# A change to a kernel

A Trainium2 kernel in Tile for eight cores. Each change is traced through the code before it is run; then its result is given, and at the end why.

## The inputs

From the reference program:

~~~python
kernel_name = 'mk_conv_seq_d1_conv_nchw256_8f67ee'
_drawn_inputs = setup_float32
def setup_float32(seed: int = 0):
    np.random.seed(seed)
    _w = jnp.asarray
    def _rec_inputs():
        import jax
        import jax.numpy as jnp
        _gk = jax.random.key(0)
        x = 7.22e-05 + 1 * jax.random.normal(jax.random.fold_in(_gk, 1), (32, 256, 32, 32), jnp.float32)
        return x
    x = _rec_inputs()
    def _L0_conv_setup():
        import jax, jax.numpy as jnp
        import numpy as np
        GROUPS = 8
        EPS = 1e-05
        def _group_norm(x, w, b):
            B, C, H, W = x.shape
            xr = x.reshape(B, GROUPS, C // GROUPS, H, W)
            mean = xr.mean(axis=(2, 3, 4), keepdims=True)
            var = xr.var(axis=(2, 3, 4), keepdims=True)
            h = (xr - mean) * jax.lax.rsqrt(var + EPS)
            h = h.reshape(B, C, H, W)
            return h * w[None, :, None, None] + b[None, :, None, None]
        key = jax.random.key(0)
        ks = jax.random.split(key, 4)
        B, C, H, W = (32, 256, 32, 32)
        x = jax.random.normal(ks[0], (B, C, H, W), dtype=jnp.float32)
        norm_w = jnp.ones((C,), dtype=jnp.float32)
        norm_b = jnp.zeros((C,), dtype=jnp.float32)
        qkv_w = jax.random.normal(ks[1], (3 * C, C), dtype=jnp.float32) * (1.0 / np.sqrt(C))
        qkv_b = jnp.zeros((3 * C,), dtype=jnp.float32)
        proj_w = jax.random.normal(ks[2], (C, C), dtype=jnp.float32) * (1.0 / np.sqrt(C))
        proj_b = jnp.zeros((C,), dtype=jnp.float32)
        return {'x': x, 'norm_w': norm_w, 'norm_b': norm_b, 'qkv_w': qkv_w, 'qkv_b': qkv_b, 'proj_w': proj_w, 'proj_b': proj_b}
    _L0_conv_all = _L0_conv_setup()
    _L0_conv_in = {k: v for k, v in _L0_conv_all.items() if k in ('norm_w', 'norm_b', 'qkv_w', 'qkv_b', 'proj_w', 'proj_b', )}
    del _L0_conv_all
    return {
        "x": x,
        "L0_conv_norm_w": _L0_conv_in["norm_w"],
        "L0_conv_norm_b": _L0_conv_in["norm_b"],
        "L0_conv_qkv_w": _L0_conv_in["qkv_w"],
        "L0_conv_qkv_b": _L0_conv_in["qkv_b"],
        "L0_conv_proj_w": _L0_conv_in["proj_w"],
        "L0_conv_proj_b": _L0_conv_in["proj_b"],
    }
def setup_float32(seed=0):
    import zlib
    import numpy as np
    out = dict(_drawn_inputs(seed))
    spreads = {'L0_conv_norm_w': (1.0, 0.2),
     'L0_conv_norm_b': (0.0, 0.1),
     'L0_conv_qkv_b': (0.0, 0.1),
     'L0_conv_proj_b': (0.0, 0.1)}
    factors = {}
    for name, (base, spread) in spreads.items():
        noise = np.random.default_rng([zlib.crc32(name.encode()), seed]).standard_normal(out[name].shape)
        drawn = base * np.exp(spread * noise) if base else spread * noise
        out[name] = jnp.asarray(drawn.astype(out[name].dtype))
    for name, factor in factors.items():
        out[name] = (out[name] * factor).astype(out[name].dtype)
    return out
def setup_inputs():
    return {k: jnp.asarray(v).astype(jnp.bfloat16) for k, v in setup_float32(0).items()}
~~~

## The kernel

This version passes the check below.

~~~python
import itertools
from concourse import mybir
from concourse import bass
from concourse.libnrt import PhysicalAddress, get_dma_mask_from_physical, logical_to_physical_core_id
from concourse.masks import make_identity
BF = mybir.dt.bfloat16
F32 = mybir.dt.float32
ALU = mybir.AluOpType
ACTF = mybir.ActivationFunctionType
ENG = mybir.EngineType
NB = 4
BLOCKS = [(b, q, 512) for b in range(NB - 1) for q in (0, 512)]
BLOCKS += [(NB - 1, q, 256) for q in range(0, 1024, 256)]
NCH = len(BLOCKS)
LN_SAFE = 40.0
def input_shard_spec():
    return {}
def target_of(arm):
    rank = arm.logical % 8
    pa = PhysicalAddress.from_phys(
        logical_to_physical_core_id(arm.logical - rank, arm.node_id_4), node_id=arm.node_id_4
    )
    return rank, pa
def kernel(tc, ins, outs):
    nc = tc.nc
    x = ins["x"].rearrange("b c h w -> b c (h w)")
    out = outs[0].rearrange("b c h w -> b c (h w)")
    with (
        tc.sbuf_pool(name="big", bufs=1) as big,
        tc.sbuf_pool(name="work", bufs=2) as work,
        tc.psum_pool(name="ps", bufs=2) as ps,
        tc.manual_schedule(engines={ENG.PE, ENG.Activation, ENG.DVE, ENG.Pool, ENG.SP}),
    ):
        land = [big.tile([128, 2, 7, nq], BF, name=f"land{n}") for n, (_, _, nq) in enumerate(BLOCKS)]
        xt = [big.tile([128, 2, 1024], BF, name=f"xt{b}") for b in range(NB)]
        wqkv = big.tile([128, 6, 256], BF, name="wqkv")
        wp = big.tile([128, 2, 256], BF, name="wp")
        vrow = big.tile([14, 128], BF, name="vrow")
        nc.scalar.preload_act_table_set("natural_log_exp_and_others")
        for arm in tc.SwitchCoreId([ENG.SP, ENG.Activation], n=128):
            src = x[arm.logical % 8 * NB].rearrange("(h p) n -> p h n", p=128)
            nc.sync.dma_start(out=xt[0][:, 0:1], in_=src[:, 0:1])
            nc.scalar.dma_start(out=xt[0][:, 1:2], in_=src[:, 1:2])
        nc.scalar.dma_start(out=wqkv[:], in_=ins["L0_conv_qkv_w"].rearrange("(t p) c -> p t c", p=128))
        nc.scalar.dma_start(out=wp[:], in_=ins["L0_conv_proj_w"].rearrange("(t p) c -> p t c", p=128))
        r0 = 0
        for nm, n in (("L0_conv_norm_w", 2), ("L0_conv_norm_b", 2), ("L0_conv_qkv_b", 6), ("L0_conv_proj_b", 2)):
            nc.sync.dma_start(out=vrow[r0:r0 + n, :], in_=ins[nm].rearrange("(t p) -> t p", p=128))
            r0 += n
        warm = big.tile([128, 512], BF, name="warm")
        nc.vector.memset(warm[:], 0.0)
        ident = big.tile([128, 128], BF, name="ident")
        make_identity(nc, ident[:])
        G = big.tile([128, 128], F32, name="G")
        nc.vector.memset(G[:], 0.0)
        for g in range(4):
            nc.vector.memset(G[32 * g:32 * g + 32, 32 * g:32 * g + 32], 1.0 / 32)
        ones = big.tile([128, 128], BF, name="ones")
        nc.gpsimd.memset(ones[:], 1.0)
        spare = work.tile([128, 8, 512], BF, name="P", tag="P")
        junk = spare[:, 0:2, :].rearrange("p a n -> p (a n)")
        mine = big.tile([128, NCH], F32, name="mine")
        flags = big.tile([128, 7, NCH], F32, name="flags")
        nc.gpsimd.memset(flags[:], 0.0)
        def mm_tile(dt=F32, n=512):
            return ps.tile([128, n], dt, name="mm", tag="mm", bufs=4)
        def sp_tile(dt=F32, n=2 * 512):
            return ps.tile([128, n], dt, name="sp", tag="sp", bufs=2)
        wps = sp_tile(F32, 512)
        def warm_up(k):
            for _ in range(k):
                nc.tensor.matmul(wps[:], lhsT=warm[:, 0:128], rhs=warm[:], start=True, stop=True)
        warm_up(9)
        M32 = big.tile([128, 2, 256], F32, name="M32")
        Mbf = big.tile([128, 2, 256], BF, name="Mbf")
        W32 = big.tile([128, 2, 256], F32, name="W32")
        Wbf = big.tile([128, 2, 256], BF, name="Wbf")
        wpT = big.tile([128, 2, 256], BF, name="wpT")
        vec = big.tile([128, 12], F32, name="vec")
        vecb = big.tile([128, 12], BF, name="vecb")
        cst = big.tile([128, 4], F32, name="cst")
        vt = [big.tile([128, 8, 256], BF, name=f"vt{i}") for i in range(2)]
        state = [dict() for _ in range(NB)]
        late = []
        def flush():
            todo = sorted(late, key=lambda t: t[0])
            late.clear()
            for _, f in todo:
                f()
        def stats_dve(b, h):
            s = state[b]
            if "mv" not in s:
                s["mv"] = work.tile([128, 2, 2], F32, name="mv", tag="mv")
            st = work.tile([128, 2, 6], F32, name="st", tag="st")
            ag = work.tile([128, 2], F32, name="ag", tag="ag")
            for i in range(2):
                nc.vector.bn_stats(st[:, i, :], xt[b][:, h, i * 512:(i + 1) * 512])
            nc.vector.bn_aggr(ag[:], st[:].rearrange("p a s -> p (a s)"))
            nc.vector.tensor_copy(s["mv"][:, 0, h:h + 1], ag[:, 0:1])
            nc.vector.scalar_tensor_tensor(s["mv"][:, 1, h:h + 1], ag[:, 0:1], ag[:, 0:1], ag[:, 1:2],
                                           op0=ALU.mult, op1=ALU.add)
        def stats_act(b, h):
            s = state[b]
            if "mv" not in s:
                s["mv"] = work.tile([128, 2, 2], F32, name="mv", tag="mv")
            nc.scalar.activation(junk, xt[b][:, h, :], ACTF.Identity, scale=1.0 / 1024,
                                 accum_out=s["mv"][:, 0, h:h + 1])
            nc.scalar.activation(junk, xt[b][:, h, :], ACTF.Square, scale=1.0 / 32,
                                 accum_out=s["mv"][:, 1, h:h + 1])
        def group(b):
            s = state[b]
            gps = mm_tile(F32, 4)
            nc.tensor.matmul(gps[:], lhsT=G[:], rhs=s["mv"][:].rearrange("p s h -> p (s h)"), start=True, stop=True)
            v2 = work.tile([128, 2], F32, name="v2", tag="v2")
            r = work.tile([128, 2], F32, name="r", tag="r")
            a = work.tile([128, 2], F32, name="a", tag="a")
            gm = work.tile([128, 2], F32, name="gm", tag="gm")
            mb = work.tile([128, 2], BF, name="mb", tag="mb")
            nc.vector.tensor_copy(gm[:], gps[:, 0:2])
            nc.vector.tensor_mul(v2[:], gm[:], gm[:])
            nc.vector.scalar_tensor_tensor(v2[:], gps[:, 2:4], 1e-5, v2[:], op0=ALU.add, op1=ALU.subtract)
            nc.scalar.activation(v2[:], v2[:], ACTF.Ln)
            nc.scalar.activation(r[:], v2[:], ACTF.Exp, scale=-0.5)
            nc.gpsimd.tensor_copy(mb[:], gm[:])
            nc.gpsimd.tensor_tensor(a[:], r[:], vec[:, 0:2], op=ALU.mult)
            s.update(r=r, a=a, mb=mb)
        def scale_one(b, key, src):
            s = state[b]
            s[key] = dst = work.tile([128, 2, 256], BF, name=key, tag=key)
            if key == "Mb" or b == 0:
                nc.vector.tensor_scalar_mul(dst[:, 0, :], src[:, 0, :], s["r"][:, 0:1])
                if b or key == "Wb":
                    nc.vector.tensor_scalar_mul(dst[:, 1, :], src[:, 1, :], s["r"][:, 1:2])
                else:
                    nc.scalar.activation(dst[:, 1, :], src[:, 1, :], ACTF.Identity, scale=s["r"][:, 1:2])
            else:
                for h in range(2):
                    nc.gpsimd.tensor_scalar_mul(dst[:, h, :], src[:, h, :], s["r"][:, h:h + 1])
        def offset(b, key, w, k):
            s = state[b]
            ups = mm_tile(F32, 2)
            for h in range(2):
                for c in range(2):
                    nc.tensor.matmul(ups[:, h:h + 1], lhsT=s[w][:, c, h * 128:(h + 1) * 128],
                                     rhs=s["mb"][:, c:c + 1], start=(c == 0), stop=(c == 1))
            s[key] = u = work.tile([128, 2], F32, name=key, tag=key, bufs=3)
            nc.vector.tensor_sub(u[:], cst[:, 2 * k:2 * k + 2], ups[:])
            if k == 0:
                nc.vector.tensor_mul(u[:], u[:], s["a"][:])
        def proj_t(b, q, h):
            s = state[b]
            if "t" not in s:
                s["t"] = work.tile([128, 2, 1024], BF, name="t", tag="t")
            p = mm_tile()
            for c in range(2):
                nc.tensor.matmul(p[:], lhsT=s["Mb"][:, c, h * 128:(h + 1) * 128],
                                 rhs=xt[b][:, c, q * 512:(q + 1) * 512], start=(c == 0), stop=(c == 1))
            return p
        def evac_t(b, q, h, p):
            s = state[b]
            dst = s["t"][:, h, q * 512:(q + 1) * 512]
            if h:
                nc.vector.tensor_scalar(dst, p[:], s["a"][:, h:h + 1], s["ut"][:, h:h + 1],
                                        op0=ALU.mult, op1=ALU.add)
            else:
                nc.scalar.activation(dst, p[:], ACTF.Identity, scale=s["a"][:, h:h + 1], bias=s["ut"][:, h:h + 1])
        def proj_v(b, j):
            s = state[b]
            p = mm_tile()
            for jj in range(2):
                for c in range(2):
                    nc.tensor.matmul(p[:, jj * 256:(jj + 1) * 256],
                                     lhsT=xt[b][:, c, (2 * j + jj) * 128:(2 * j + jj + 1) * 128],
                                     rhs=s["Wb"][:, c, :], start=(c == 0), stop=(c == 1))
            dst = vt[b % 2][:, 2 * j:2 * j + 2, :]
            copy = nc.vector.tensor_copy if j % 2 else nc.scalar.copy
            late.append((0, lambda: copy(dst, p[:].rearrange("p (j n) -> p j n", j=2))))
        blk = [dict() for _ in range(NCH)]
        def scores(n):
            b, q0, nq = BLOCKS[n]
            s = state[b]
            P = work.tile([128, 8, nq], BF, name="P", tag="P")
            A = work.tile([128, 2, nq], BF, name="A", tag="A")
            D = work.tile([128, nq], BF, name="D", tag="D")
            blk[n].update(P=P, D=D)
            def add(k):
                if k == 1:
                    nc.vector.tensor_add(A[:], P[:, 0:2, :], P[:, 2:4, :])
                else:
                    nc.vector.tensor_add(A[:], A[:], P[:, 2 * k:2 * k + 2, :])
                if k == 3:
                    nc.vector.tensor_add(D[:], A[:, 0, :], A[:, 1, :])
            g = 1024 // nq
            for k in range(8 // g):
                sp = sp_tile()
                for jj in range(g):
                    j = g * k + jj
                    for c in range(2):
                        nc.tensor.matmul(sp[:, jj * nq:(jj + 1) * nq], lhsT=xt[b][:, c, j * 128:(j + 1) * 128],
                                         rhs=s["t"][:, c, q0:q0 + nq], start=(c == 0), stop=(c == 1))
                flush()
                nc.scalar.activation(P[:, g * k:g * k + g, :], sp[:].rearrange("p (j n) -> p j n", j=g),
                                     ACTF.Exp, scale=1.0 / 16)
                for m in range(g * k // 2, g * (k + 1) // 2):
                    if m:
                        late.append((1, lambda m=m: add(m)))
                yield
        def attend(n, cc):
            b, q0, nq = BLOCKS[n]
            P, D = blk[n]["P"], blk[n]["D"]
            og = work.tile([128, 2, nq], BF, name="og", tag="og", bufs=3)
            rz = work.tile([128, 512], F32, name="rz", tag="rz")
            blk[n]["og"] = og
            def invert(zb):
                ln = work.tile([128, 512], F32, name="ln", tag="ln")
                nc.scalar.activation(ln[:, 0:nq], zb[:, 0:nq], ACTF.Ln)
                nc.scalar.activation(rz[:, 0:nq], ln[:, 0:nq], ACTF.Exp, scale=-1.0)
                late.append((3, lambda: nc.vector.tensor_reduce(
                    mine[:, n:n + 1], ln[:, 0:nq], axis=mybir.AxisListType.X, op=ALU.max, apply_absolute_value=True)))
            def finish(h, p):
                o = work.tile([128, 512], F32, name="o", tag="o")
                nc.vector.tensor_mul(o[:, 0:nq], p[:, 0:nq], rz[:, 0:nq])
                nc.vector.scalar_tensor_tensor(og[:, h, :], o[:, 0:nq], state[b]["uo"][:, h:h + 1],
                                               xt[b][:, h, q0:q0 + nq], op0=ALU.add, op1=ALU.add)
                ship(n, h, cc)
            for h in range(2):
                p = mm_tile()
                for jq in range(2):
                    for j in range(4 * jq, 4 * jq + 4):
                        nc.tensor.matmul(p[:, 0:nq], lhsT=vt[b % 2][:, j, h * 128:(h + 1) * 128], rhs=P[:, j, :],
                                         start=(j == 0), stop=(j == 7))
                    if h == 0 and jq == 1:
                        zb = mm_tile()
                        nc.tensor.matmul(zb[:, 0:nq], lhsT=ones[:], rhs=D[:], start=True, stop=True)
                        late.append((0, lambda zb=zb: invert(zb)))
                    if jq == 1:
                        late.append((2, lambda h=h, p=p: finish(h, p)))
                    yield
        def ship(n, h, cc):
            b, q0, nq = BLOCKS[n]
            og, sem = blk[n]["og"], cc.sems[2 * n + h]
            nc.sync.dma_start(out=out[b, h * 128:(h + 1) * 128, q0:q0 + nq], in_=og[:, h, :])
            for arm in tc.SwitchCoreId([ENG.Pool, ENG.SP], n=128):
                rank, pa = target_of(arm)
                if rank:
                    cc.remote_dma(
                        land[n][:, h, rank - 1], og[:, h, :], remote_sem=sem, pid=pa.pnc, routing_id=pa.rid,
                        dma_engine_mask=get_dma_mask_from_physical(arm.pa.phys, pa.phys),
                    )
                else:
                    if n + h == 0:
                        cc.wait_entry_barrier(synchronizes=[*(t[:] for t in land), flags[:]])
                    tot = 0
                    for r in range(1, 8):
                        src = logical_to_physical_core_id(arm.logical + r, arm.node_id_4)
                        tot += get_dma_mask_from_physical(src, arm.pa.phys).bit_count()
                    cc.wait_inc(sem, tot, acquire=[land[n][:, h]])
                    dst = out.rearrange("(r b) (h p) n -> b h p r n", b=NB, p=128)
                    nc.sync.dma_start(out=dst[b, h, :, 1:8, q0:q0 + nq], in_=land[n][:, h])
        def ship_flags(cc):
            for arm in tc.SwitchCoreId([ENG.Pool], n=128):
                rank, pa = target_of(arm)
                if rank:
                    cc.remote_dma(
                        flags[:, rank - 1], mine[:], remote_sem=cc.sems[2 * NCH], pid=pa.pnc, routing_id=pa.rid,
                        dma_engine_mask=get_dma_mask_from_physical(arm.pa.phys, pa.phys),
                    )
                else:
                    tot = 0
                    for r in range(1, 8):
                        src = logical_to_physical_core_id(arm.logical + r, arm.node_id_4)
                        tot += get_dma_mask_from_physical(src, arm.pa.phys).bit_count()
                    cc.wait_inc(cc.sems[2 * NCH], tot, acquire=[flags[:]])
        def run(*streams):
            todo = [[0, k, g] for k, g in streams]
            while todo:
                st = min(todo, key=lambda t: (t[0] + 0.5) / t[1])
                st[0] += 1
                if next(st[2], "end") == "end" or st[0] == st[1]:
                    for _ in st[2]:
                        pass
                    todo.remove(st)
        with tc.collective(replica_groups=[list(range(8))], shared_outs=[*(t[:] for t in land), flags[:]], sems=2 * NCH + 1) as cc:
            stats_act(0, 0)
            stats_dve(0, 1)
            for b in range(1, NB):
                nc.vector.memset(xt[b][:, 0:2, 0:1], 0.0)
            for arm in tc.SwitchCoreId([ENG.SP], n=128):
                for b in range(1, NB):
                    nc.sync.dma_start(out=xt[b][:], in_=x[arm.logical % 8 * NB + b].rearrange("(h p) n -> p h n", p=128))
            mps = sp_tile(F32, 512)
            for h in range(2):
                for o in range(2):
                    nc.tensor.matmul(mps[:, h * 256:(h + 1) * 256], lhsT=wqkv[:, o, h * 128:(h + 1) * 128],
                                     rhs=wqkv[:, 2 + o, :], start=(o == 0), stop=(o == 1))
            vps = mm_tile(BF, 16)
            nc.tensor.transpose(vps[:, 0:12], vrow[0:12, :], ident[0:12, 0:12])
            nc.vector.tensor_copy(vec[:], vps[:, 0:12])
            nc.gpsimd.tensor_copy(vecb[:], vec[:])
            for h in range(2):
                nc.scalar.activation(M32[:, h, :], mps[:, h * 256:(h + 1) * 256], ACTF.Identity, scale=vec[:, h:h + 1])
            group(0)
            tps = mm_tile(BF)
            for o in range(2):
                for t in range(2):
                    nc.tensor.transpose(tps[:, o * 256 + t * 128:o * 256 + (t + 1) * 128],
                                        wp[:, t, o * 128:(o + 1) * 128], ident[:])
            warm_up(3)
            nc.vector.tensor_copy(Mbf[:], mps[:, 0:512].rearrange("p (h n) -> p h n", h=2))
            scale_one(0, "Mb", M32)
            p00 = proj_t(0, 0, 0)
            p01 = proj_t(0, 0, 1)
            cps = ps.tile([128, 4], F32, name="sp", tag="sp", bufs=2)
            for h in range(2):
                hs = slice(h * 128, (h + 1) * 128)
                for o in range(2):
                    nc.tensor.matmul(cps[:, h:h + 1], lhsT=wqkv[:, 2 + o, hs], rhs=vecb[:, 4 + o:5 + o],
                                     start=(o == 0), stop=False)
                for c in range(2):
                    nc.tensor.matmul(cps[:, h:h + 1], lhsT=Mbf[:, c, hs], rhs=vecb[:, 2 + c:3 + c],
                                     start=False, stop=(c == 1))
            nc.vector.tensor_copy(cst[:, 0:2], cps[:, 0:2])
            offset(0, "ut", "Mb", 0)
            evac_t(0, 0, 0, p00)
            evac_t(0, 0, 1, p01)
            nc.vector.tensor_copy(wpT[:], tps[:].rearrange("p (h n) -> p h n", h=2))
            p10 = proj_t(0, 1, 0)
            p11 = proj_t(0, 1, 1)
            evac_t(0, 1, 0, p10)
            gw = mm_tile()
            for h in range(2):
                for o in range(2):
                    nc.tensor.matmul(gw[:, h * 256:(h + 1) * 256], lhsT=wqkv[:, 4 + o, h * 128:(h + 1) * 128],
                                     rhs=wpT[:, o, :], start=(o == 0), stop=(o == 1))
            for h in range(2):
                nc.vector.tensor_scalar_mul(W32[:, h, :], gw[:, h * 256:(h + 1) * 256], vec[:, h:h + 1])
            scale_one(0, "Wb", W32)
            evac_t(0, 1, 1, p11)
            nc.vector.tensor_copy(Wbf[:], gw[:].rearrange("p (h n) -> p h n", h=2))
            def const_v():
                cps = mm_tile(F32, 2)
                for h in range(2):
                    hs = slice(h * 128, (h + 1) * 128)
                    for o in range(2):
                        nc.tensor.matmul(cps[:, h:h + 1], lhsT=wpT[:, o, hs], rhs=vecb[:, 8 + o:9 + o],
                                         start=(o == 0), stop=False)
                    for c in range(2):
                        nc.tensor.matmul(cps[:, h:h + 1], lhsT=Wbf[:, c, hs], rhs=vecb[:, 2 + c:3 + c],
                                         start=False, stop=(c == 1))
                nc.vector.tensor_add(cst[:, 2:4], cps[:], vec[:, 10:12])
                offset(0, "uo", "Wb", 1)
                yield
            def stats(b):
                for h in range(2):
                    stats_dve(b, h)
                    yield
            def pause():
                yield
            def scales(b):
                group(b)
                yield
                scale_one(b, "Mb", M32)
                scale_one(b, "Wb", W32)
                yield
            def make_t(b):
                for q in range(2):
                    for h in range(2):
                        if q + h == 0:
                            p = proj_t(b, 0, 0)
                            offset(b, "ut", "Mb", 0)
                        else:
                            p = proj_t(b, q, h)
                        late.append((0, lambda q=q, h=h, p=p: evac_t(b, q, h, p)))
                        yield
            def make_v(b):
                for j in range(4):
                    proj_v(b, j)
                    if b and j == 1:
                        offset(b, "uo", "Wb", 1)
                    yield
            def s_len(n):
                return 8 * BLOCKS[n][2] // 1024
            for n in range(NCH):
                b, q0, nq = BLOCKS[n]
                streams = [(s_len(n), scores(n))]
                if n:
                    streams.append((4, attend(n - 1, cc)))
                if n == 0:
                    streams.append((5, itertools.chain(make_v(0), const_v())))
                    streams.append((3, itertools.chain(pause(), stats(1))))
                elif n == 1:
                    streams.append((6, itertools.chain(scales(1), make_t(1))))
                elif q0 == 0:
                    streams.append((4, make_v(b)))
                    if b + 1 < NB:
                        streams.append((4, itertools.chain(stats(b + 1), scales(b + 1))))
                elif q0 == 512 and b + 1 < NB:
                    streams.append((4, make_t(b + 1)))
                run(*streams)
            flush()
            for k in range(4):
                if k == 0:
                    tail = attend(NCH - 1, cc)
                next(tail)
                flush()
            ship_flags(cc)
            top = big.tile([128, 2], F32, name="top")
            safe = big.tile([128, 1], mybir.dt.int32, name="safe")
            nc.vector.tensor_reduce(top[:, 0:1], flags[:].rearrange("p r k -> p (r k)"), axis=mybir.AxisListType.X, op=ALU.max)
            nc.vector.tensor_reduce(top[:, 1:2], mine[:], axis=mybir.AxisListType.X, op=ALU.max)
            nc.vector.tensor_scalar(safe[:], top[:, 0:1], top[:, 1:2], LN_SAFE, op0=ALU.max, op1=ALU.is_le)
        def redo(b):
            xf = xt[0]
            nc.sync.dma_start(out=xf[:], in_=x[bass.ds(b, 1)].rearrange("o (h p) n -> p (o h) n", p=128))
            k = 0
            s = state[0] = dict()
            for h in range(2):
                stats_dve(k, h)
            group(k)
            scale_one(k, "Mb", M32)
            scale_one(k, "Wb", W32)
            offset(k, "ut", "Mb", 0)
            offset(k, "uo", "Wb", 1)
            for q in range(2):
                for h in range(2):
                    evac_t(k, q, h, proj_t(k, q, h))
            for j in range(4):
                proj_v(k, j)
                flush()
            with tc.For_i(0, 1024, 128) as q0:
                qs = bass.ds(q0, 128)
                sp = sp_tile()
                for g in range(2):
                    for c in range(2):
                        nc.tensor.matmul(sp[:, g * 512:(g + 1) * 512], lhsT=s["t"][:, c, qs],
                                         rhs=xf[:, c, g * 512:(g + 1) * 512], start=(c == 0), stop=(c == 1))
                m = work.tile([128, 1], F32, name="m", tag="m")
                z = work.tile([128, 1], F32, name="z", tag="z")
                nc.vector.tensor_reduce(m[:], sp[:], axis=mybir.AxisListType.X, op=ALU.max)
                nc.vector.tensor_scalar_mul(m[:], m[:], -1.0 / 16)
                both = work.tile([128, 8, 512], BF, name="P", tag="P")
                P = both[:, 0:2, :].rearrange("p a n -> p (a n)")
                PT = both[:, 2:4, :].rearrange("p a n -> p (a n)")
                nc.scalar.activation(P, sp[:], ACTF.Exp, scale=1.0 / 16, bias=m[:], accum_out=z[:])
                nc.vector.reciprocal(z[:], z[:])
                nc.vector.tensor_scalar_mul(P, P, z[:])
                pp = sp_tile(BF, 1024)
                for j in range(8):
                    nc.tensor.transpose(pp[:, j * 128:(j + 1) * 128], P[:, j * 128:(j + 1) * 128], ident[:])
                nc.scalar.copy(PT, pp[:])
                og = work.tile([128, 2, 128], BF, name="og", tag="og", bufs=3)
                for h in range(2):
                    av = mm_tile()
                    for j in range(8):
                        nc.tensor.matmul(av[:, 0:128], lhsT=vt[k % 2][:, j, h * 128:(h + 1) * 128],
                                         rhs=PT[:, j * 128:(j + 1) * 128], start=(j == 0), stop=(j == 7))
                    nc.vector.scalar_tensor_tensor(og[:, h, :], av[:, 0:128], s["uo"][:, h:h + 1], xf[:, h, qs],
                                                   op0=ALU.add, op1=ALU.add)
                nc.sync.dma_start(out=out[bass.ds(b, 1), :, qs].rearrange("o (h p) n -> p (o h) n", p=128), in_=og[:])
        ok = nc.values_load(safe[0:1, 0:1], min_val=0, max_val=1)
        with tc.If(ok == 0, preferred_fallthrough_block=False):
            with tc.For_i(0, NB * 8, 1) as b:
                redo(b)
~~~

## The check

Each version is built for the chip and then run in the instruction-level simulator with its race detector on. The run must end, and the outputs must be finite and agree with the reference within bounds. A version can fail by a data race, a semaphore race, a deadlock, NaN or inf, wrong values, a read of memory that it has not written, or a refusal by the build. The simulator fills memory that was never written with NaN and refuses most reads of bytes that still belong to an earlier tile. Tile gives a tile its slot at its first write; tiles of one tag take their slots in the order in which the code first writes them, while other ready work may be reordered; a deadlock over slots is found when the kernel is built.

## Change 1, to the kernel above

~~~diff
--- before.py
+++ after.py
@@ -12,6 +12,7 @@
 BLOCKS = [(b, q, 512) for b in range(NB - 1) for q in (0, 512)]
 BLOCKS += [(NB - 1, q, 256) for q in range(0, 1024, 256)]
 NCH = len(BLOCKS)
+CHUNKS = [c for n, (b, _, _) in enumerate(BLOCKS) for c in ([(n, (0, 1))] if b < NB - 1 else [(n, (0,)), (n, (1,))])]
 LN_SAFE = 40.0
 def input_shard_spec():
     return {}
@@ -31,7 +32,7 @@
         tc.psum_pool(name="ps", bufs=2) as ps,
         tc.manual_schedule(engines={ENG.PE, ENG.Activation, ENG.DVE, ENG.Pool, ENG.SP}),
     ):
-        land = [big.tile([128, 2, 7, nq], BF, name=f"land{n}") for n, (_, _, nq) in enumerate(BLOCKS)]
+        land = [big.tile([128, 7, 2, nq] if b < NB - 1 else [128, 2, 7, nq], BF, name=f"land{n}") for n, (b, _, nq) in enumerate(BLOCKS)]
         xt = [big.tile([128, 2, 1024], BF, name=f"xt{b}") for b in range(NB)]
         wqkv = big.tile([128, 6, 256], BF, name="wqkv")
         wp = big.tile([128, 2, 256], BF, name="wp")
@@ -40,7 +41,8 @@
         for arm in tc.SwitchCoreId([ENG.SP, ENG.Activation], n=128):
             src = x[arm.logical % 8 * NB].rearrange("(h p) n -> p h n", p=128)
             nc.sync.dma_start(out=xt[0][:, 0:1], in_=src[:, 0:1])
-            nc.scalar.dma_start(out=xt[0][:, 1:2], in_=src[:, 1:2])
+            for i in range(2):
+                nc.scalar.dma_start(out=xt[0][:, 1:2, i * 512:(i + 1) * 512], in_=src[:, 1:2, i * 512:(i + 1) * 512])
         nc.scalar.dma_start(out=wqkv[:], in_=ins["L0_conv_qkv_w"].rearrange("(t p) c -> p t c", p=128))
         nc.scalar.dma_start(out=wp[:], in_=ins["L0_conv_proj_w"].rearrange("(t p) c -> p t c", p=128))
         r0 = 0
@@ -124,18 +126,16 @@
             nc.gpsimd.tensor_copy(mb[:], gm[:])
             nc.gpsimd.tensor_tensor(a[:], r[:], vec[:, 0:2], op=ALU.mult)
             s.update(r=r, a=a, mb=mb)
-        def scale_one(b, key, src):
+        def scale_one(b, key, src, urgent=False):
             s = state[b]
             s[key] = dst = work.tile([128, 2, 256], BF, name=key, tag=key)
-            if key == "Mb" or b == 0:
-                nc.vector.tensor_scalar_mul(dst[:, 0, :], src[:, 0, :], s["r"][:, 0:1])
-                if b or key == "Wb":
-                    nc.vector.tensor_scalar_mul(dst[:, 1, :], src[:, 1, :], s["r"][:, 1:2])
+            for h in range(2):
+                if urgent:
+                    nc.vector.tensor_scalar(dst[:, h, :], src[:, h, :], s["r"][:, h:h + 1], vec[:, h:h + 1],
+                                            op0=ALU.mult, op1=ALU.mult)
                 else:
-                    nc.scalar.activation(dst[:, 1, :], src[:, 1, :], ACTF.Identity, scale=s["r"][:, 1:2])
-            else:
-                for h in range(2):
-                    nc.gpsimd.tensor_scalar_mul(dst[:, h, :], src[:, h, :], s["r"][:, h:h + 1])
+                    eng = nc.vector if key == "Mb" else nc.gpsimd
+                    eng.tensor_scalar_mul(dst[:, h, :], src[:, h, :], s["a"][:, h:h + 1])
         def offset(b, key, w, k):
             s = state[b]
             ups = mm_tile(F32, 2)
@@ -222,47 +222,59 @@
                 nc.vector.tensor_mul(o[:, 0:nq], p[:, 0:nq], rz[:, 0:nq])
                 nc.vector.scalar_tensor_tensor(og[:, h, :], o[:, 0:nq], state[b]["uo"][:, h:h + 1],
                                                xt[b][:, h, q0:q0 + nq], op0=ALU.add, op1=ALU.add)
-                ship(n, h, cc)
+                hs = next(hs for m, hs in CHUNKS if m == n and h in hs)
+                if h == hs[-1]:
+                    ship(n, hs, cc)
+            last = n == NCH - 1
+            av = []
             for h in range(2):
                 p = mm_tile()
+                av.append(p)
                 for jq in range(2):
                     for j in range(4 * jq, 4 * jq + 4):
                         nc.tensor.matmul(p[:, 0:nq], lhsT=vt[b % 2][:, j, h * 128:(h + 1) * 128], rhs=P[:, j, :],
                                          start=(j == 0), stop=(j == 7))
-                    if h == 0 and jq == 1:
+                    if (h, jq) == ((1, 0) if last else (0, 1)):
                         zb = mm_tile()
                         nc.tensor.matmul(zb[:, 0:nq], lhsT=ones[:], rhs=D[:], start=True, stop=True)
                         late.append((0, lambda zb=zb: invert(zb)))
-                    if jq == 1:
-                        late.append((2, lambda h=h, p=p: finish(h, p)))
+                    if (h, jq) == ((1, 0) if last else (0, 1)):
+                        late.append((2, lambda p=av[0]: finish(0, p)))
+                    elif h == jq == 1:
+                        late.append((2, lambda p=p: finish(1, p)))
                     yield
-        def ship(n, h, cc):
+        def ship(n, hs, cc):
             b, q0, nq = BLOCKS[n]
-            og, sem = blk[n]["og"], cc.sems[2 * n + h]
-            nc.sync.dma_start(out=out[b, h * 128:(h + 1) * 128, q0:q0 + nq], in_=og[:, h, :])
+            og, sem = blk[n]["og"], cc.sems[CHUNKS.index((n, hs))]
+            h0, h1 = hs[0], hs[-1] + 1
+            whole = len(hs) == 2
+            nc.sync.dma_start(out=out[b, h0 * 128:h1 * 128, q0:q0 + nq].rearrange("(h p) n -> p h n", p=128),
+                              in_=og[:, h0:h1, :])
             for arm in tc.SwitchCoreId([ENG.Pool, ENG.SP], n=128):
                 rank, pa = target_of(arm)
                 if rank:
                     cc.remote_dma(
-                        land[n][:, h, rank - 1], og[:, h, :], remote_sem=sem, pid=pa.pnc, routing_id=pa.rid,
+                        land[n][:, rank - 1] if whole else land[n][:, h0, rank - 1],
+                        og[:] if whole else og[:, h0, :], remote_sem=sem, pid=pa.pnc, routing_id=pa.rid,
                         dma_engine_mask=get_dma_mask_from_physical(arm.pa.phys, pa.phys),
                     )
                 else:
-                    if n + h == 0:
+                    if n == 0:
                         cc.wait_entry_barrier(synchronizes=[*(t[:] for t in land), flags[:]])
                     tot = 0
                     for r in range(1, 8):
                         src = logical_to_physical_core_id(arm.logical + r, arm.node_id_4)
                         tot += get_dma_mask_from_physical(src, arm.pa.phys).bit_count()
-                    cc.wait_inc(sem, tot, acquire=[land[n][:, h]])
+                    cc.wait_inc(sem, tot, acquire=[land[n][:] if whole else land[n][:, h0]])
                     dst = out.rearrange("(r b) (h p) n -> b h p r n", b=NB, p=128)
-                    nc.sync.dma_start(out=dst[b, h, :, 1:8, q0:q0 + nq], in_=land[n][:, h])
+                    for h in hs:
+                        nc.sync.dma_start(out=dst[b, h, :, 1:8, q0:q0 + nq], in_=land[n][:, :, h] if whole else land[n][:, h])
         def ship_flags(cc):
             for arm in tc.SwitchCoreId([ENG.Pool], n=128):
                 rank, pa = target_of(arm)
                 if rank:
                     cc.remote_dma(
-                        flags[:, rank - 1], mine[:], remote_sem=cc.sems[2 * NCH], pid=pa.pnc, routing_id=pa.rid,
+                        flags[:, rank - 1], mine[:], remote_sem=cc.sems[len(CHUNKS)], pid=pa.pnc, routing_id=pa.rid,
                         dma_engine_mask=get_dma_mask_from_physical(arm.pa.phys, pa.phys),
                     )
                 else:
@@ -270,7 +282,7 @@
                     for r in range(1, 8):
                         src = logical_to_physical_core_id(arm.logical + r, arm.node_id_4)
                         tot += get_dma_mask_from_physical(src, arm.pa.phys).bit_count()
-                    cc.wait_inc(cc.sems[2 * NCH], tot, acquire=[flags[:]])
+                    cc.wait_inc(cc.sems[len(CHUNKS)], tot, acquire=[flags[:]])
         def run(*streams):
             todo = [[0, k, g] for k, g in streams]
             while todo:
@@ -280,7 +292,7 @@
                     for _ in st[2]:
                         pass
                     todo.remove(st)
-        with tc.collective(replica_groups=[list(range(8))], shared_outs=[*(t[:] for t in land), flags[:]], sems=2 * NCH + 1) as cc:
+        with tc.collective(replica_groups=[list(range(8))], shared_outs=[*(t[:] for t in land), flags[:]], sems=len(CHUNKS) + 1) as cc:
             stats_act(0, 0)
             stats_dve(0, 1)
             for b in range(1, NB):
@@ -293,24 +305,19 @@
                 for o in range(2):
                     nc.tensor.matmul(mps[:, h * 256:(h + 1) * 256], lhsT=wqkv[:, o, h * 128:(h + 1) * 128],
                                      rhs=wqkv[:, 2 + o, :], start=(o == 0), stop=(o == 1))
+            nc.scalar.copy(M32[:], mps[:, 0:512].rearrange("p (h n) -> p h n", h=2))
             vps = mm_tile(BF, 16)
             nc.tensor.transpose(vps[:, 0:12], vrow[0:12, :], ident[0:12, 0:12])
             nc.vector.tensor_copy(vec[:], vps[:, 0:12])
             nc.gpsimd.tensor_copy(vecb[:], vec[:])
-            for h in range(2):
-                nc.scalar.activation(M32[:, h, :], mps[:, h * 256:(h + 1) * 256], ACTF.Identity, scale=vec[:, h:h + 1])
+            nc.gpsimd.tensor_copy(Mbf[:], M32[:])
             group(0)
             tps = mm_tile(BF)
             for o in range(2):
                 for t in range(2):
                     nc.tensor.transpose(tps[:, o * 256 + t * 128:o * 256 + (t + 1) * 128],
                                         wp[:, t, o * 128:(o + 1) * 128], ident[:])
-            warm_up(3)
-            nc.vector.tensor_copy(Mbf[:], mps[:, 0:512].rearrange("p (h n) -> p h n", h=2))
-            scale_one(0, "Mb", M32)
-            p00 = proj_t(0, 0, 0)
-            p01 = proj_t(0, 0, 1)
-            cps = ps.tile([128, 4], F32, name="sp", tag="sp", bufs=2)
+            cps = mm_tile(F32, 2)
             for h in range(2):
                 hs = slice(h * 128, (h + 1) * 128)
                 for o in range(2):
@@ -319,24 +326,27 @@
                 for c in range(2):
                     nc.tensor.matmul(cps[:, h:h + 1], lhsT=Mbf[:, c, hs], rhs=vecb[:, 2 + c:3 + c],
                                      start=False, stop=(c == 1))
-            nc.vector.tensor_copy(cst[:, 0:2], cps[:, 0:2])
+            warm_up(2)
+            nc.vector.tensor_copy(wpT[:], tps[:].rearrange("p (h n) -> p h n", h=2))
+            nc.vector.tensor_copy(cst[:, 0:2], cps[:])
+            scale_one(0, "Mb", M32, True)
             offset(0, "ut", "Mb", 0)
+            p00 = proj_t(0, 0, 0)
+            p01 = proj_t(0, 0, 1)
             evac_t(0, 0, 0, p00)
             evac_t(0, 0, 1, p01)
-            nc.vector.tensor_copy(wpT[:], tps[:].rearrange("p (h n) -> p h n", h=2))
-            p10 = proj_t(0, 1, 0)
-            p11 = proj_t(0, 1, 1)
-            evac_t(0, 1, 0, p10)
             gw = mm_tile()
             for h in range(2):
                 for o in range(2):
                     nc.tensor.matmul(gw[:, h * 256:(h + 1) * 256], lhsT=wqkv[:, 4 + o, h * 128:(h + 1) * 128],
                                      rhs=wpT[:, o, :], start=(o == 0), stop=(o == 1))
-            for h in range(2):
-                nc.vector.tensor_scalar_mul(W32[:, h, :], gw[:, h * 256:(h + 1) * 256], vec[:, h:h + 1])
-            scale_one(0, "Wb", W32)
+            p10 = proj_t(0, 1, 0)
+            p11 = proj_t(0, 1, 1)
+            nc.vector.tensor_copy(W32[:], gw[:].rearrange("p (h n) -> p h n", h=2))
+            evac_t(0, 1, 0, p10)
+            scale_one(0, "Wb", W32, True)
             evac_t(0, 1, 1, p11)
-            nc.vector.tensor_copy(Wbf[:], gw[:].rearrange("p (h n) -> p h n", h=2))
+            nc.gpsimd.tensor_copy(Wbf[:], W32[:])
             def const_v():
                 cps = mm_tile(F32, 2)
                 for h in range(2):
@@ -382,6 +392,8 @@
                 return 8 * BLOCKS[n][2] // 1024
             for n in range(NCH):
                 b, q0, nq = BLOCKS[n]
+                if n == 2:
+                    flush()
                 streams = [(s_len(n), scores(n))]
                 if n:
                     streams.append((4, attend(n - 1, cc)))
@@ -389,7 +401,7 @@
                     streams.append((5, itertools.chain(make_v(0), const_v())))
                     streams.append((3, itertools.chain(pause(), stats(1))))
                 elif n == 1:
-                    streams.append((6, itertools.chain(scales(1), make_t(1))))
+                    streams.append((7, itertools.chain(pause(), scales(1), make_t(1))))
                 elif q0 == 0:
                     streams.append((4, make_v(b)))
                     if b + 1 < NB:
~~~

### Trace

1. Hunks in order.
- `CHUNKS`: new list of (block, halves).
- `land`: shape [128,7,2,512] for n=0..5, [128,2,7,256] for n=6..9.
- `xt[0][:,1:2]` load: two DMAs of 512 columns.
- `scale_one`: multiplies by `a`, or by `r` and `vec` if urgent; some work changes engine.
- `attend`/`finish`: shipping per chunk; last block's `zb` is later; list `av`.
- `ship`, `ship_flags`: new semaphore indices, shapes, acquire ranges.
- `sems`: `len(CHUNKS)+1`.
- Prologue: `Mbf`, `Wbf` written by another engine; `cps` moves from tag sp to mm; PE order changes.
- `flush()` at n==2; the n==1 stream has 7 steps with a `pause()`.

2. `CHUNKS` count. Blocks 0..5 give one entry each, 6..9 give two: 6+8=14. `sems=15`, indices 0..13 for chunks, 14 for flags. `CHUNKS.index((n, hs))` finds the tuples that `finish` took from the same list. No index is shared, so no wait can be met by another chunk's increments.

3. Shapes in `ship`. For n=0, `hs=(0,1)`, h0=0, h1=2: local out is 256 rows rearranged to [128,2,512], and `og[:,0:2,:]` is the same. Remote: `land[0][:, rank-1]` is [128,2,512], matching `og[:]`. Readback `land[n][:, :, h]` is [128,7,512], matching `dst[b,h,:,1:8,...]`. For n=9, `hs=(1,)`: out rows 128..255 become [128,1,256] against `og[:,1:2,:]`; remote is `land[9][:,1,rank-1]` [128,256] against `og[:,1,:]`; readback `land[9][:,1]` is [128,7,256]. Partition is dim 0 everywhere. All agree.

4. Does one remote DMA in place of two break the count? `tot` sums mask bits over seven senders, and each sender now issues exactly one DMA on that semaphore, as each did before per half. The acquire covers `land[n][:]`, both halves, before both readbacks. The Trainium skill's page on DMA says only the full count means all data landed, and the wait is for the full `tot`. Whether the helper's increments depend on the AP's rank is not printed; the outer dim is 128 on both sides as before.

5. Entry barrier. `if n == 0` could run twice if block 0 had two chunks; it has one, `(0,(0,1))`, so the barrier is executed once, ahead of the first `wait_inc`.

6. Is `og` complete when shipped? For n=0..5, `finish(0)` writes half 0 and does not ship since `h != hs[-1]`; `finish(1)` writes half 1 and ships; for n=6..9 each `finish` ships the half that it wrote. Every nonlast attend queues `finish(0)` at (0,1) and `finish(1)` at (1,1). In the last: (1,0) queues `invert` key 0 and `finish(0)` with `av[0]` key 2; (1,1) queues `finish(1)`. Sorted flush writes `rz` before its reader.

7. Does the last block's `mine` column still get written before the flags ship? At k=2, `flush()` runs `invert`, which appends the key-3 reduce after `late.clear()`. At k=3 the flush runs `finish(1)` and then the reduce. `ship_flags` follows. All ten columns are written.

8. Scaling algebra. Before: `M32 = w*M`, `Mb = M32*r`. Now `M32 = M`; urgent gives M*r*`vec[:,h]`, others M*`a`, with `a = r*vec[:,0:2]`. `vrow` rows 0,1 are the norm weight, so these agree. `W32` likewise loses `vec` at the copy and regains it. `redo` calls without urgent, and `group(k)` sets `a` first. `Mbf` and `Wbf` remain unscaled. The two pointer scalars are both F32, so they have the same dtype, as the skill's VectorE page requires. Gpsimd operands `M32`, `W32`, `a` are SBUF.

9. Prologue writers. ACT copies all of `M32` from `mps[:,0:512]`; Pool copies `Mbf` from it; PE reads `Mbf` in `cps`; Pool's `mb` and `a` follow. ACT order: stats, M32 copy, then Ln/Exp. M32 copy needs only PE's `mps`, which needs the weight DMA. No cycle. `wpT` is copied on DVE before `gw` reads it. `W32` is copied before urgent `Wb` and before Pool's `Wbf`; `const_v` reads `Wbf` later. In `cps`, the h=0 group is finished before h=1's start clears the bank bits, so nothing is lost.

10. Prologue slots of mm (4): vps, gps, tps, cps, ups, p00, p01, gw, p10, p11. ups needs vps, freed by the `vec` copy. p00 uses gps's, freed in `group`. p01 needs tps's, whose `wpT` copy now precedes the ups read. gw needs cps's, freed by the `cst` copy. p10 needs ups's; p11 needs p00's, freed by evac. Each freeing read is ahead in its engine's order of anything that waits for the newer tile. Tag sp: wps and mps hold both slots; the first scores tiles take them after `warm_up(2)` and the M32 copy. Banks: 4+2*2=8, unchanged.

11. Block n=1 with 7 steps. Positions T .07,.21,.36,.50,.64,.79,.93; S and A .125,.375,.625,.875. PE mm order: av0, gps, zb, pT1, ups. Suspicion: at ups four older tiles exist and av0 and zb have their readers in `late`. gps was read immediately on DVE in `group(1)`, so live are av0, zb, pT1, leaving one free.
Would strict rotation hang, as ups would want av0's slot? Rotation is ruled out by block 3, which is unchanged: there T2 wants a fifth tile while av0 waits, and its DVE evac (key 0) is issued ahead of `finish` (key 2), which would be a cycle. Slots come from the free pool, so ups gets gps's.
S at .625 flushes av0, zb and pT1; then av1, pT2, pT3 are live; .875 flushes pT2 and pT3; pT4 follows. Never above four.

12. Does stream 7 end fully? Items: 1+2+4=7. `scores(2)` reads `t` columns 0..511 of b=1, whose evacs (q=0) were flushed at .625 and .875; the q=1,h=1 evac goes out in the new `flush()` at n==2, so it is earlier than needed. That flush also emits `finish(1)` of block 0 and add(3) of block 1, both with their inputs already coded; `D` is written before attend(1)'s `zb`.

13. Final attend: p0 at k=0, p1 and zb at k=2, with attend(8) flushed by `flush()` before: three live. The split `xt[0]` load covers columns 0..1023, and `stats_dve(0,1)` reads both.

14. Tag lifetimes. `a(b)` is read by the `ut` offset and the evacs in its own batch, and by the Mb, Wb scales where they are not urgent; with two buffers, a(2) in block 2 replaces a(0), last read in the prologue. `og` has three buffers and in blocks 0..5 now ships at `finish(1)`; its next reuse is three blocks on. SBUF sizes do not grow: `land` only permutes dims.

15. Weighing. No fault was found. The riskiest access is the rank-3 remote DMA into `land[n][:, rank-1]` with readback by `land[n][:, :, h]`; it is closed by `cc.wait_inc(sem, tot, acquire=[land[n][:] ...])`. The next is the ups slot in block 1, closed by the immediate DVE reads of gps. The forecast is that the version passes, with remaining doubt about the unseen remote helper.

Verdict before the run: it passes the check (chance of passing: 88 in 100).

### Result

The version passed the check.

## Why change 1 passed

A near version read memory that it had not written, or went out of bounds:

~~~text
concourse.bass_interp.WorkerFailure: Worker process crashed during simulation: 2 (exit code 1), 3 (exit code 1), 4 (exit code 1), 5 (exit code 1), 6 (exit code 1), 7 (exit code 1), 8 (exit code 1)
Worker 2 raised RuntimeError: Attempt to read data for sbuf tensor rz_3796 (id: 174) accessed memory that's potentially conflicting with
- rz_2941 (line 212, id: 157)
(The other workers' errors are in this exception's `raised`, and on stderr.)
~~~

From that version to this one:

~~~diff
--- before.py
+++ after.py
@@ -227,6 +227,8 @@
                     ship(n, hs, cc)
             last = n == NCH - 1
+            av = []
             for h in range(2):
                 p = mm_tile()
+                av.append(p)
                 for jq in range(2):
                     for j in range(4 * jq, 4 * jq + 4):
@@ -237,6 +239,8 @@
                         nc.tensor.matmul(zb[:, 0:nq], lhsT=ones[:], rhs=D[:], start=True, stop=True)
                         late.append((0, lambda zb=zb: invert(zb)))
-                    if jq == 1:
-                        late.append((2, lambda h=h, p=p: finish(h, p)))
+                    if (h, jq) == ((1, 0) if last else (0, 1)):
+                        late.append((2, lambda p=av[0]: finish(0, p)))
+                    elif h == jq == 1:
+                        late.append((2, lambda p=p: finish(1, p)))
                     yield
         def ship(n, hs, cc):
~~~

The easiest place to break is the last block's normaliser. `zb` now comes at (1,0) when `last`, so `invert`, the only writer of `rz`, enters `late` at k=2. The closing loop calls `flush()` after each `next(tail)`, so anything queued at k=1 is emitted before that. `finish(0)` reads `rz[:, 0:nq]`. The line `if (h, jq) == ((1, 0) if last else (0, 1))` above `late.append((2, lambda p=av[0]: finish(0, p)))` queues it with `invert` at k=2, and `sorted(late, ...)` puts key 0 before key 2. `av[0]` keeps the half-0 accumulator, since `p` is by then the half-1 tile.

The near version queued `finish` under `if jq == 1`. In the last block that put `finish(0)` into the k=1 flush, with `rz` not yet written. The message reports just such a read: `rz_3796` conflicts with the older tile `rz_2941`. It is the last block's `rz`: in every other block `invert` and `finish(0)` are both queued at (0,1), in the near version as in this one, so the differing lines change only the last block's order.

The deciding rule comes from the check's text: a tile gets its slot at its first write, and the simulator refuses most reads of bytes that still belong to an earlier tile. The kernel before the change was safe because `zb` was always made at `h == 0 and jq == 1`.

On a chip. No chip run of this version is shown, and a pass in the simulator leaves that open.

The trace in hindsight. The forecast was right. Step 6 decided it: for the last block "(1,0) queues `invert` key 0 and `finish(0)` with `av[0]` key 2", and the sorted flush writes `rz` before its reader; step 7 adds that the flags column is still written at k=3. Step 15 ranks the merged remote DMA and the `ups` slot as riskiest, while the near run shows the `rz` order to be the place that broke. Step 4 rested on the unseen remote helper; the pass settles in the simulator that one send per chunk meets `tot`. It also settles that block 1's slots build. Step 11 inferred the allocation from an unchanged block instead of from a stated rule.

To carry over. When a change moves the step that produces a value within a queue of deferred closures, check for each variant of the schedule, the last block above all, that no flush lies between the queueing of a reader and a later queueing of its writer, and that the reader still holds the right tile.
